# A change to a kernel

A Trainium2 kernel in Tile. Each change is traced through the code before it is run; then its result is given, and at the end why.

## The inputs

From the reference program:

~~~python
kernel_name = 'mk_adj_preln_d2_adj_512_5e125e'
~~~

The reference program's inputs, by name, type and shape:

~~~text
x: float32 [128, 128, 512]
adj: float32 [128, 128, 128]
L0_gnn_W1: float32 [1024, 512]
L0_gnn_b1: float32 [1024]
L0_gnn_gamma: float32 [1024]
L0_gnn_beta: float32 [1024]
L0_gnn_W2: float32 [512, 1024]
L0_gnn_b2: float32 [512]
L1_gnn_W: float32 [512, 1024]
~~~

## The kernel

This version passes the check below.

~~~python
from contextlib import ExitStack
import concourse.bass as bass
import concourse.tile as tile
from concourse import mybir
from concourse._compat import with_exitstack
FP = mybir.dt.float32
AF = mybir.ActivationFunctionType
ALU = mybir.AluOpType
AX = mybir.AxisListType
PSUM = bass.MemoryType.PSUM
DRAM = bass.MemoryType.DRAM
EPS_LN = 1e-5
EPS_DEG = 1e-6
TINY = 1.1754943508222875e-38
@with_exitstack
def gnn_kernel(
    ctx: ExitStack,
    tc: tile.TileContext,
    x: bass.AP,
    adj: bass.AP,
    w1t: bass.AP,
    b1: bass.AP,
    gamma: bass.AP,
    beta: bass.AP,
    w2t: bass.AP,
    b2: bass.AP,
    wt: bass.AP,
    out: bass.AP,
):
    nc = tc.nc
    N, C, D = x.shape
    DH = w1t.shape[1]
    P = 128
    KD, KH = D // P, DH // P
    assert C == P and D == 512 and DH == 2 * D
    const = ctx.enter_context(tc.tile_pool(name="const", bufs=1))
    pool = ctx.enter_context(tc.tile_pool(name="pool", bufs=2))
    dram = ctx.enter_context(tc.tile_pool(name="dram", bufs=3, space=DRAM))
    psum = ctx.enter_context(tc.tile_pool(name="psum", bufs=7, space=PSUM))
    psmall = ctx.enter_context(tc.tile_pool(name="psmall", bufs=1, space=PSUM))
    def bank(name):
        return psum.tile([P, 512], FP, tag="ps", name=name)
    X, ADJ, ADJB = {}, {}, {}
    B = 32
    Q = P // B
    def load_blocks(dst, src):
        for j in range(Q):
            nc.sync.dma_start(
                out=dst[B * j : B * (j + 1), :].rearrange("b (i a) -> b i a", a=B),
                in_=src.rearrange("(i b) (j a) -> j b i a", b=B, a=B)[j],
            )
    def spread_blocks(dst, src, width, tag):
        K = width // P
        t = pool.tile([P, width], FP, tag=tag + "bt", name="bt")
        nc.vector.transpose(t, src)
        d = dram.tile([P, width], FP, tag=tag + "d", name="scratch")
        nc.sync.dma_start(out=d, in_=t)
        for jj in range(Q):
            for i in range(Q):
                nc.sync.dma_start(
                    out=dst[B * jj : B * (jj + 1), :, B * i : B * (i + 1)],
                    in_=d[B * i : B * (i + 1)].rearrange("a (j k b) -> j a k b", j=Q, k=K)[jj],
                )
    def load(b):
        X[b] = pool.tile([P, D], FP, tag="x", name="x_t", bufs=5)
        ADJ[b] = pool.tile([P, P], FP, tag="adj", name="adj_t", bufs=4)
        ADJB[b] = pool.tile([P, P], FP, tag="adjb", name="adjb", bufs=4)
        nc.sync.dma_start(out=ADJ[b], in_=adj[b])
        load_blocks(ADJB[b], adj[b])
        nc.sync.dma_start(out=X[b], in_=x[b])
    w1 = const.tile([P, KD, DH], FP, name="w1")
    w2 = const.tile([P, KH, D], FP, name="w2")
    w3 = const.tile([P, 2 * KD, D], FP, name="w3")
    b1_bc = const.tile([P, DH], FP, name="b1_bc")
    b2_bc = const.tile([P, D], FP, name="b2_bc")
    gb = const.tile([P, 2, KH], FP, name="gb")
    nc.scalar.dma_start(out=w1, in_=w1t.rearrange("(k p) h -> p k h", p=P))
    nc.scalar.dma_start(out=b1_bc, in_=b1.partition_broadcast(P))
    for jj in range(Q):
        part = slice(B * jj, B * (jj + 1))
        for i, v in enumerate((gamma, beta)):
            src = v.rearrange("(l a) (j h) -> j a h l", a=B, j=Q)[jj]
            for h in range(2):
                nc.gpsimd.dma_start(out=gb[part, i, 4 * h : 4 * h + 4], in_=src[:, h, :])
        nc.gpsimd.dma_start(out=w2[part], in_=w2t.rearrange("(j k a) o -> j a k o", j=Q, a=B)[jj])
    nc.gpsimd.dma_start(out=b2_bc, in_=b2.partition_broadcast(P))
    for jj in range(Q):
        nc.gpsimd.dma_start(out=w3[B * jj : B * (jj + 1), :KD, :],
                            in_=wt[:D].rearrange("(j k a) o -> j a k o", j=Q, a=B)[jj])
    nc.gpsimd.dma_start(out=w3[:, KD:, :], in_=wt[D:].rearrange("(k p) o -> p k o", p=P))
    eps = const.tile([P, 1], FP, name="eps")
    nc.vector.memset(eps, EPS_LN)
    betas = const.tile([P, KH, P], FP, name="betas")
    c0 = const.tile([P, D], FP, name="c0")
    def prepare_w2():
        nc.vector.tensor_copy(betas, gb[:, 1, :].unsqueeze(2).to_broadcast([P, KH, P]))
        pc = bank("pc")
        for k in range(KH):
            nc.tensor.matmul(pc, betas[:, k, :], w2[:, k, :], start=(k == 0), stop=(k == KH - 1))
        nc.vector.tensor_copy(c0, pc)
        for k in range(KH):
            nc.vector.tensor_scalar(w2[:, k, :], w2[:, k, :], gb[:, 0, k : k + 1], None, ALU.mult)
    def ln_stats(src, width, tag):
        st = pool.tile([P, width // 512, 6], FP, tag=tag + "st", name="st")
        for i in range(width // 512):
            nc.vector.bn_stats(st[:, i, :], src[:, i * 512 : (i + 1) * 512])
        mv = pool.tile([P, 2], FP, tag=tag + "mv", name="mv", bufs=3)
        nc.vector.bn_aggr(mv, st.rearrange("p i s -> p (i s)"))
        sd = pool.tile([P, 1], FP, tag=tag + "sd", name="sd", bufs=3)
        nc.scalar.activation(sd, mv[:, 1:2], AF.Sqrt, bias=eps)
        return mv, sd
    def ln_scale(mv, sd, tag):
        rs = pool.tile([P, 2], FP, tag=tag + "rs", name="rs", bufs=3)
        nc.vector.reciprocal(rs[:, 0:1], sd)
        nc.vector.scalar_tensor_tensor(rs[:, 1:2], mv[:, 0:1], -1.0, rs[:, 0:1], ALU.mult, ALU.mult)
        return rs
    def ln_relu(dst, src, mv, sd, tag):
        rs = ln_scale(mv, sd, tag)
        nc.scalar.activation(dst, src, AF.Relu, bias=rs[:, 1:2], scale=rs[:, 0:1])
    ST1, ST2, ST3 = {}, {}, {}
    HT, ANB, ANT, SB, S, DN = ({} for _ in range(6))
    H0, XB, Z1, R, NT, G, X1, H3, H3T, AGT = ({} for _ in range(10))
    def stats_and_incidence(b):
        ST1[b] = ln_stats(X[b], D, "l1")
        a = ADJ.pop(b)
        deg = pool.tile([P, 1], FP, tag="deg", name="deg")
        nc.vector.tensor_reduce(deg, a, AX.X, ALU.add)
        rdeg = pool.tile([P, 1], FP, tag="rdeg", name="rdeg")
        nc.vector.tensor_scalar(rdeg, deg, EPS_DEG, None, ALU.max)
        nc.vector.reciprocal(rdeg, rdeg)
        an = pool.tile([P, P], FP, tag="an", name="an")
        nc.vector.tensor_scalar(an, a, rdeg, None, ALU.mult)
        d = dram.tile([P, P], FP, tag="and", name="an_scratch")
        nc.sync.dma_start(out=d, in_=an)
        ANB[b] = pool.tile([P, P], FP, tag="anb", name="anb")
        load_blocks(ANB[b], d)
        at = pool.tile([P, P], FP, tag="adjt", name="adjt")
        nc.vector.transpose(at, ADJB.pop(b))
        HT[b] = pool.tile([P, P], FP, tag="ht", name="ht", bufs=3)
        cnt = pool.tile([P, 1], FP, tag="cnt", name="cnt")
        nc.vector.tensor_scalar(HT[b], at, 0.0, None, ALU.not_equal, ALU.add, accum_out=cnt)
        be = pool.tile([P, 1], FP, tag="be", name="be")
        nc.vector.tensor_scalar(be, cnt, 1.0, None, ALU.max)
        nc.vector.reciprocal(be, be)
        SB[b] = pool.tile([P, P + 1], FP, tag="sb", name="sb", bufs=3)
        nc.vector.tensor_scalar(SB[b][:, :P], HT[b], be, None, ALU.mult)
        nc.vector.tensor_copy(SB[b][:, P : P + 1], at[:, 0:1])
    def norm_and_transposes(b):
        H0[b] = pool.tile([P, D], FP, tag="h0", name="h0", bufs=4)
        ln_relu(H0[b], X[b], *ST1.pop(b), "l1")
        ANT[b] = pool.tile([P, P], FP, tag="ant", name="ant", bufs=13)
        nc.vector.transpose(ANT[b], ANB.pop(b))
        XB[b] = pool.tile([P, D], FP, tag="xb", name="xb", bufs=11)
        nc.gpsimd.tensor_tensor(XB[b], X.pop(b), H0[b], ALU.add)
    def node_matrix(b):
        ps = psmall.tile([P, P + 1], FP, tag="ps_s", name="ps_s")
        nc.tensor.matmul(ps, HT.pop(b), SB.pop(b), start=True, stop=True)
        S[b] = pool.tile([P, P], FP, tag="s", name="s", bufs=11)
        nc.scalar.activation(S[b], ps[:, :P], AF.Copy)
        dn = pool.tile([P, 1], FP, tag="dn", name="dn")
        nc.vector.tensor_copy(dn, ps[:, P : P + 1])
        inv = pool.tile([P, 1], FP, tag="inv", name="inv")
        nc.vector.tensor_scalar(inv, dn, TINY, None, ALU.max)
        nc.vector.reciprocal(inv, inv)
        DN[b] = pool.tile([P, 1], FP, tag="dinv", name="dinv", bufs=11)
        nc.vector.scalar_tensor_tensor(DN[b], dn, 0.0, inv, ALU.is_gt, ALU.mult)
    def conv1_nodes(b):
        pz = bank("pz1")
        h = H0.pop(b)
        for k in range(KD):
            nc.tensor.matmul(pz[:, k * P : (k + 1) * P], h[:, k * P : (k + 1) * P], S[b],
                             start=True, stop=True)
        Z1[b] = pool.tile([P, KD, P], FP, tag="z1", name="z1")
        nc.scalar.activation(Z1[b].rearrange("p k c -> p (k c)"), pz, AF.Copy)
    def conv1_weights(b):
        z = Z1.pop(b)
        R[b] = pool.tile([P, DH], FP, tag="r", name="r", bufs=4)
        for j in range(DH // 512):
            cols = slice(j * 512, (j + 1) * 512)
            po = bank("po1")
            for k in range(KD):
                nc.tensor.matmul(po, z[:, k, :], w1[:, k, cols], start=(k == 0), stop=(k == KD - 1))
            nc.vector.scalar_tensor_tensor(R[b][:, cols], po, DN[b], b1_bc[:, cols], ALU.mult, ALU.add)
        nc.scalar.activation(R[b], R[b], AF.Relu)
    def inner_stats(b):
        ST2[b] = ln_stats(R[b], DH, "l2")
    def inner_norm(b):
        mv, sd = ST2.pop(b)
        rs = pool.tile([P, 1], FP, tag="l2rs", name="l2rs")
        nc.vector.reciprocal(rs, sd)
        nc.vector.tensor_scalar(R[b], R[b], mv[:, 0:1], rs, ALU.subtract, ALU.mult)
    def inner_transposes(b):
        NT[b] = pool.tile([P, KH, P], FP, tag="nt", name="nt", bufs=3)
        spread_blocks(NT[b], R.pop(b), DH, "n")
    def conv2_weights(b):
        n = NT.pop(b)
        pg = bank("pg")
        for k in range(KH):
            nc.tensor.matmul(pg, n[:, k, :], w2[:, k, :], start=(k == 0), stop=(k == KH - 1))
        G[b] = pool.tile([P, D], FP, tag="g", name="g")
        nc.vector.tensor_tensor(G[b], pg, c0, ALU.add)
        nc.gpsimd.tensor_tensor(XB[b], XB[b], b2_bc, ALU.add)
    def conv2_nodes(b):
        py = bank("py")
        nc.tensor.matmul(py, S.pop(b), G.pop(b), start=True, stop=True)
        X1[b] = pool.tile([P, D], FP, tag="x1", name="x1", bufs=5)
        nc.vector.scalar_tensor_tensor(X1[b], py, DN.pop(b), XB.pop(b), ALU.mult, ALU.add)
        ST3[b] = ln_stats(X1[b], D, "l3")
    def norm_layer1(b):
        H3[b] = pool.tile([P, D], FP, tag="h3", name="h3", bufs=3)
        ln_relu(H3[b], X1[b], *ST3.pop(b), "l3")
        H3T[b] = pool.tile([P, KD, P], FP, tag="h3t", name="h3t", bufs=4)
        spread_blocks(H3T[b], H3[b], D, "h")
    def aggregate(b):
        h, an = H3.pop(b), ANT.pop(b)
        pa = bank("pag")
        for k in range(KD):
            nc.tensor.matmul(pa[:, k * P : (k + 1) * P], h[:, k * P : (k + 1) * P], an,
                             start=True, stop=True)
        AGT[b] = pool.tile([P, KD, P], FP, tag="agt", name="agt")
        nc.scalar.activation(AGT[b].rearrange("p k c -> p (k c)"), pa, AF.Copy)
    def finish(b):
        h, g = H3T.pop(b), AGT.pop(b)
        po = bank("po2")
        for k in range(2 * KD):
            lhs = h[:, k, :] if k < KD else g[:, k - KD, :]
            nc.tensor.matmul(po, lhs, w3[:, k, :], start=(k == 0), stop=(k == 2 * KD - 1))
        o = pool.tile([P, D], FP, tag="o", name="o", bufs=3)
        nc.vector.scalar_tensor_tensor(o, po, 0.0, X1.pop(b), ALU.max, ALU.add)
        nc.sync.dma_start(out=out[b], in_=o)
    ahead = 2
    stages = [
        (0, load),
        (ahead, stats_and_incidence),
        (ahead + 1, norm_and_transposes),
        (ahead + 2, node_matrix),
        (ahead + 3, conv1_nodes),
        (ahead + 4, conv1_weights),
        (ahead + 5, inner_stats),
        (ahead + 6, inner_norm),
        (ahead + 7, inner_transposes),
        (ahead + 9, conv2_weights),
        (ahead + 10, conv2_nodes),
        (ahead + 11, norm_layer1),
        (ahead + 12, aggregate),
        (ahead + 13, finish),
    ]
    for t in range(N + stages[-1][0]):
        if t == ahead + 5:
            prepare_w2()
        if t < N:
            load(t)
        for lag, stage in reversed(stages[1:]):
            if 0 <= t - lag < N:
                stage(t - lag)
_OUT = ((128, 128, 512), "float32")
def kernel(x, adj, L0_gnn_W1, L0_gnn_b1, L0_gnn_gamma, L0_gnn_beta, L0_gnn_W2, L0_gnn_b2, L1_gnn_W):
    import numpy as np
    import concourse.bacc as bacc
    from concourse.bass_utils import run_bass_kernel_spmd
    given = {
        "x": np.asarray(x),
        "adj": np.asarray(adj),
        "w1t": np.asarray(L0_gnn_W1).T,
        "b1": np.asarray(L0_gnn_b1),
        "gamma": np.asarray(L0_gnn_gamma).reshape(-1, 128).T,
        "beta": np.asarray(L0_gnn_beta).reshape(-1, 128).T,
        "w2t": np.asarray(L0_gnn_W2).T,
        "b2": np.asarray(L0_gnn_b2),
        "wt": np.asarray(L1_gnn_W).T,
    }
    nc = bacc.Bacc("TRN2", target_bir_lowering=False, num_devices=1)
    arrays, args = {}, []
    for name, a in given.items():
        a = np.ascontiguousarray(a)
        arrays[f"in_{name}_dram"] = a
        args.append(nc.dram_tensor(f"in_{name}_dram", a.shape, mybir.dt.from_np(a.dtype), kind="ExternalInput").ap())
    shape, dtype = _OUT
    args.append(nc.dram_tensor("out_dram", shape, mybir.dt.from_np(np.dtype(dtype)), kind="ExternalOutput").ap())
    with tile.TileContext(nc) as tc:
        gnn_kernel(tc, *args)
    r = run_bass_kernel_spmd(nc, [arrays], core_ids=[0])
    return r.results[0]["out_dram"]
~~~

## The check

Each version is built for the chip and then run in the instruction-level simulator with its race detector on. The run must end, and the outputs must be finite and agree with the reference within bounds. A version can fail by a data race, a semaphore race, a deadlock, NaN or inf, wrong values, a read of memory that it has not written, or a refusal by the build. The simulator fills memory that was never written with NaN and refuses most reads of bytes that still belong to an earlier tile. Tile gives a tile its slot at its first write; tiles of one tag take their slots in the order in which the code first writes them, while other ready work may be reordered; a deadlock over slots is found when the kernel is built. The race detector takes semaphore waits and drains, with what follows from them, as order. Queue order serves between TensorE's matmuls and transposes, except in the row-tile case below; on another engine it does not order a compute instruction's write after an earlier compute instruction's read, whatever the distance. It also counts as data races, when nothing orders them, two engines on one PSUM bank and 32-partition quadrant, reads included; two matmuls from different row tiles of one tiling mode into one bank and quadrant; and two Pool instructions in which different Q7 cores both read or both write the same 16 partitions, the cores being counted from each operand's start partition. A wait on an engine's compute instruction covers its earlier compute instructions. Most reads of SBUF or PSUM bytes last written under another tensor's name are refused, padding included.

## Change 1, to the kernel above

~~~diff
--- before.py
+++ after.py
@@ -4,6 +4,7 @@
 from concourse import mybir
 from concourse._compat import with_exitstack
 FP = mybir.dt.float32
+FR = mybir.dt.float32r
 AF = mybir.ActivationFunctionType
 ALU = mybir.AluOpType
 AX = mybir.AxisListType
@@ -12,6 +13,8 @@
 EPS_LN = 1e-5
 EPS_DEG = 1e-6
 TINY = 1.1754943508222875e-38
+DOWN = 1.0 - 2.0**-13
+ONE_UP = 1.0 + 2.0**-12
 @with_exitstack
 def gnn_kernel(
     ctx: ExitStack,
@@ -31,228 +34,427 @@
     N, C, D = x.shape
     DH = w1t.shape[1]
     P = 128
+    B = 32
+    Q = P // B
     KD, KH = D // P, DH // P
     assert C == P and D == 512 and DH == 2 * D
+    ADD, SUB, MUL, MAX, AND = ALU.add, ALU.subtract, ALU.mult, ALU.max, ALU.bitwise_and
+    copy = nc.scalar.activation
     const = ctx.enter_context(tc.tile_pool(name="const", bufs=1))
-    pool = ctx.enter_context(tc.tile_pool(name="pool", bufs=2))
+    pool = ctx.enter_context(tc.tile_pool(name="pool", bufs=1))
     dram = ctx.enter_context(tc.tile_pool(name="dram", bufs=3, space=DRAM))
-    psum = ctx.enter_context(tc.tile_pool(name="psum", bufs=7, space=PSUM))
-    psmall = ctx.enter_context(tc.tile_pool(name="psmall", bufs=1, space=PSUM))
+    psum = ctx.enter_context(tc.tile_pool(name="psum", bufs=6, space=PSUM))
     def bank(name):
-        return psum.tile([P, 512], FP, tag="ps", name=name)
-    X, ADJ, ADJB = {}, {}, {}
-    B = 32
-    Q = P // B
+        return psum.tile([P, 512], FP, tag="w", name=name)
+    def small_bank(name):
+        return psum.tile([P, 512], FP, tag="n", name=name, bufs=2)
+    b1_bc = const.tile([P, DH], FP, name="b1_bc")
+    b2_bc = const.tile([P, D], FP, name="b2_bc")
+    c0 = const.tile([P, D], FP, name="c0")
+    gb = const.tile([P, 2, KH], FP, name="gb")
+    eps = const.tile([P, 1], FP, name="eps")
+    nc.vector.memset(eps, EPS_LN)
+    def parts(tag, k, n):
+        return {m: const.tile([P, k, n], FP, name=tag + m) for m in "hld"}
+    w1, w2, w3 = parts("w1", KD, DH), parts("w2", KH, D), parts("w3", KD, DH)
+    RAW = {}
+    def raw(key, tag, chunks):
+        RAW[key] = t = pool.tile([P, chunks, 512], FP, tag=tag, name="raw")
+        return t
+    def split_weight(w, key, ks, cols, eng):
+        h, l, d = (w[m][:, ks, cols].bitcast(FR) for m in "hld")
+        a = RAW.pop(key)
+        copy(h, a, AF.Copy, scale=DOWN)
+        eng.tensor_tensor(l, a, h, SUB)
+        copy(l, l, AF.Copy, scale=4096.0)
+        eng.tensor_tensor(d, l, h, SUB)
+    HALVES = slice(0, 512), slice(512, 1024)
+    PAIRS = tuple(slice(k, k + 2) for k in range(0, KH, 2))
+    def load_w1():
+        src = w1t.rearrange("(k p) h -> p k h", p=P)
+        for half in range(2):
+            for i in range(2):
+                t = raw((1, half, i), ("r", "t1", "t2", "t3")[2 * half + i], 2)
+                nc.scalar.dma_start(out=t, in_=src[:, PAIRS[i], HALVES[half]])
+    def split_w1():
+        for half in range(2):
+            for i in range(2):
+                split_weight(w1, (1, half, i), PAIRS[i], HALVES[half],
+                             (nc.vector, nc.gpsimd)[half * i])
+    W2_TILES = ((0, 2, "t1"), (2, 2, "t2"), (4, 2, "t3"), (6, 1, "h1"), (7, 1, "h2"))
+    def load_w2():
+        src = w2t.rearrange("(j k a) o -> j a k o", j=Q, a=B)
+        for k, n, tag in W2_TILES:
+            t = raw((2, k), tag, n)
+            for j in range(Q):
+                nc.sync.dma_start(out=t[B * j : B * (j + 1)], in_=src[j, :, k : k + n])
+    def scale_w2():
+        for k, n, _ in W2_TILES:
+            for i in range(n):
+                t = RAW[2, k][:, i, :]
+                copy(t, t, AF.Copy, scale=vector_of(1, k + i))
+    def split_w2():
+        for k, n, _ in W2_TILES:
+            split_weight(w2, (2, k), slice(k, k + n), slice(0, D), nc.vector)
+    ROUNDS = tuple(tuple((c // KD, c % KD) for c in range(3 * i, min(3 * i + 3, 2 * KD)))
+                   for i in range(3))
+    def load_w3(i):
+        src = wt.rearrange("(n j k a) o -> n j a k o", n=2, j=Q, a=B)
+        for (half, k), tag in zip(ROUNDS[i], ("h1", "h2", "h3")):
+            t = raw((3, half, k), tag, 1)
+            for j in range(Q):
+                nc.sync.dma_start(out=t[B * j : B * (j + 1), 0], in_=src[1 - half, j, :, k])
+    def split_w3(i):
+        for half, k in ROUNDS[i]:
+            split_weight(w3, (3, half, k), slice(k, k + 1), HALVES[half], nc.gpsimd)
+    def load_small():
+        for dst, src in ((b1_bc, b1), (b2_bc, b2)):
+            nc.sync.dma_start(out=dst, in_=src.partition_broadcast(P))
+        for j in range(Q):
+            for i, v in enumerate((beta, gamma)):
+                nc.sync.dma_start(
+                    out=gb[B * j : B * (j + 1), i].rearrange("a (l m) -> a l m", m=2),
+                    in_=v.rearrange("(l a) (j m) -> j a l m", a=B, j=Q)[j])
+    def vector_of(i, k):
+        c = 2 * (k % 4) + k // 4
+        return gb[:, i, c : c + 1]
+    def chunk_of_w2(k):
+        return RAW[2, k][:, 0, :] if k > 5 else RAW[2, k - k % 2][:, k % 2, :]
+    def beta_row():
+        acc = pool.tile([P, D], FP, tag="A", name="acc")
+        ones = pool.tile([P, P], FP, tag="ant", name="ones", bufs=4)
+        nc.gpsimd.memset(ones, 1.0)
+        part = pool.tile([P, D], FP, tag="hbt", name="part")
+        for k in range(KH):
+            t = part if k else acc
+            nc.gpsimd.tensor_scalar(t, chunk_of_w2(k), vector_of(0, k), None, MUL)
+            if k:
+                nc.gpsimd.tensor_tensor(acc, acc, part, ADD)
+        pc = small_bank("pc")
+        nc.tensor.matmul(pc, ones, acc, start=True, stop=True)
+        nc.vector.tensor_copy(c0, pc)
+    X, ADJ, ADJB, ANT = {}, {}, {}, {}
     def load_blocks(dst, src):
         for j in range(Q):
             nc.sync.dma_start(
-                out=dst[B * j : B * (j + 1), :].rearrange("b (i a) -> b i a", a=B),
+                out=dst[B * j : B * (j + 1)].rearrange("b (i a) -> b i a", a=B),
                 in_=src.rearrange("(i b) (j a) -> j b i a", b=B, a=B)[j],
             )
-    def spread_blocks(dst, src, width, tag):
-        K = width // P
-        t = pool.tile([P, width], FP, tag=tag + "bt", name="bt")
-        nc.vector.transpose(t, src)
-        d = dram.tile([P, width], FP, tag=tag + "d", name="scratch")
-        nc.sync.dma_start(out=d, in_=t)
-        for jj in range(Q):
-            for i in range(Q):
-                nc.sync.dma_start(
-                    out=dst[B * jj : B * (jj + 1), :, B * i : B * (i + 1)],
-                    in_=d[B * i : B * (i + 1)].rearrange("a (j k b) -> j a k b", j=Q, k=K)[jj],
-                )
-    def load(b):
-        X[b] = pool.tile([P, D], FP, tag="x", name="x_t", bufs=5)
-        ADJ[b] = pool.tile([P, P], FP, tag="adj", name="adj_t", bufs=4)
-        ADJB[b] = pool.tile([P, P], FP, tag="adjb", name="adjb", bufs=4)
-        nc.sync.dma_start(out=ADJ[b], in_=adj[b])
-        load_blocks(ADJB[b], adj[b])
-        nc.sync.dma_start(out=X[b], in_=x[b])
-    w1 = const.tile([P, KD, DH], FP, name="w1")
-    w2 = const.tile([P, KH, D], FP, name="w2")
-    w3 = const.tile([P, 2 * KD, D], FP, name="w3")
-    b1_bc = const.tile([P, DH], FP, name="b1_bc")
-    b2_bc = const.tile([P, D], FP, name="b2_bc")
-    gb = const.tile([P, 2, KH], FP, name="gb")
-    nc.scalar.dma_start(out=w1, in_=w1t.rearrange("(k p) h -> p k h", p=P))
-    nc.scalar.dma_start(out=b1_bc, in_=b1.partition_broadcast(P))
-    for jj in range(Q):
-        part = slice(B * jj, B * (jj + 1))
-        for i, v in enumerate((gamma, beta)):
-            src = v.rearrange("(l a) (j h) -> j a h l", a=B, j=Q)[jj]
-            for h in range(2):
-                nc.gpsimd.dma_start(out=gb[part, i, 4 * h : 4 * h + 4], in_=src[:, h, :])
-        nc.gpsimd.dma_start(out=w2[part], in_=w2t.rearrange("(j k a) o -> j a k o", j=Q, a=B)[jj])
-    nc.gpsimd.dma_start(out=b2_bc, in_=b2.partition_broadcast(P))
-    for jj in range(Q):
-        nc.gpsimd.dma_start(out=w3[B * jj : B * (jj + 1), :KD, :],
-                            in_=wt[:D].rearrange("(j k a) o -> j a k o", j=Q, a=B)[jj])
-    nc.gpsimd.dma_start(out=w3[:, KD:, :], in_=wt[D:].rearrange("(k p) o -> p k o", p=P))
-    eps = const.tile([P, 1], FP, name="eps")
-    nc.vector.memset(eps, EPS_LN)
-    betas = const.tile([P, KH, P], FP, name="betas")
-    c0 = const.tile([P, D], FP, name="c0")
-    def prepare_w2():
-        nc.vector.tensor_copy(betas, gb[:, 1, :].unsqueeze(2).to_broadcast([P, KH, P]))
-        pc = bank("pc")
-        for k in range(KH):
-            nc.tensor.matmul(pc, betas[:, k, :], w2[:, k, :], start=(k == 0), stop=(k == KH - 1))
-        nc.vector.tensor_copy(c0, pc)
-        for k in range(KH):
-            nc.vector.tensor_scalar(w2[:, k, :], w2[:, k, :], gb[:, 0, k : k + 1], None, ALU.mult)
-    def ln_stats(src, width, tag):
-        st = pool.tile([P, width // 512, 6], FP, tag=tag + "st", name="st")
-        for i in range(width // 512):
-            nc.vector.bn_stats(st[:, i, :], src[:, i * 512 : (i + 1) * 512])
-        mv = pool.tile([P, 2], FP, tag=tag + "mv", name="mv", bufs=3)
-        nc.vector.bn_aggr(mv, st.rearrange("p i s -> p (i s)"))
-        sd = pool.tile([P, 1], FP, tag=tag + "sd", name="sd", bufs=3)
-        nc.scalar.activation(sd, mv[:, 1:2], AF.Sqrt, bias=eps)
-        return mv, sd
-    def ln_scale(mv, sd, tag):
-        rs = pool.tile([P, 2], FP, tag=tag + "rs", name="rs", bufs=3)
-        nc.vector.reciprocal(rs[:, 0:1], sd)
-        nc.vector.scalar_tensor_tensor(rs[:, 1:2], mv[:, 0:1], -1.0, rs[:, 0:1], ALU.mult, ALU.mult)
-        return rs
-    def ln_relu(dst, src, mv, sd, tag):
-        rs = ln_scale(mv, sd, tag)
-        nc.scalar.activation(dst, src, AF.Relu, bias=rs[:, 1:2], scale=rs[:, 0:1])
-    ST1, ST2, ST3 = {}, {}, {}
-    HT, ANB, ANT, SB, S, DN = ({} for _ in range(6))
-    H0, XB, Z1, R, NT, G, X1, H3, H3T, AGT = ({} for _ in range(10))
-    def stats_and_incidence(b):
-        ST1[b] = ln_stats(X[b], D, "l1")
-        a = ADJ.pop(b)
-        deg = pool.tile([P, 1], FP, tag="deg", name="deg")
-        nc.vector.tensor_reduce(deg, a, AX.X, ALU.add)
-        rdeg = pool.tile([P, 1], FP, tag="rdeg", name="rdeg")
-        nc.vector.tensor_scalar(rdeg, deg, EPS_DEG, None, ALU.max)
-        nc.vector.reciprocal(rdeg, rdeg)
-        an = pool.tile([P, P], FP, tag="an", name="an")
-        nc.vector.tensor_scalar(an, a, rdeg, None, ALU.mult)
-        d = dram.tile([P, P], FP, tag="and", name="an_scratch")
-        nc.sync.dma_start(out=d, in_=an)
-        ANB[b] = pool.tile([P, P], FP, tag="anb", name="anb")
-        load_blocks(ANB[b], d)
-        at = pool.tile([P, P], FP, tag="adjt", name="adjt")
-        nc.vector.transpose(at, ADJB.pop(b))
-        HT[b] = pool.tile([P, P], FP, tag="ht", name="ht", bufs=3)
-        cnt = pool.tile([P, 1], FP, tag="cnt", name="cnt")
-        nc.vector.tensor_scalar(HT[b], at, 0.0, None, ALU.not_equal, ALU.add, accum_out=cnt)
-        be = pool.tile([P, 1], FP, tag="be", name="be")
-        nc.vector.tensor_scalar(be, cnt, 1.0, None, ALU.max)
-        nc.vector.reciprocal(be, be)
-        SB[b] = pool.tile([P, P + 1], FP, tag="sb", name="sb", bufs=3)
-        nc.vector.tensor_scalar(SB[b][:, :P], HT[b], be, None, ALU.mult)
-        nc.vector.tensor_copy(SB[b][:, P : P + 1], at[:, 0:1])
-    def norm_and_transposes(b):
-        H0[b] = pool.tile([P, D], FP, tag="h0", name="h0", bufs=4)
-        ln_relu(H0[b], X[b], *ST1.pop(b), "l1")
-        ANT[b] = pool.tile([P, P], FP, tag="ant", name="ant", bufs=13)
-        nc.vector.transpose(ANT[b], ANB.pop(b))
-        XB[b] = pool.tile([P, D], FP, tag="xb", name="xb", bufs=11)
-        nc.gpsimd.tensor_tensor(XB[b], X.pop(b), H0[b], ALU.add)
-    def node_matrix(b):
-        ps = psmall.tile([P, P + 1], FP, tag="ps_s", name="ps_s")
-        nc.tensor.matmul(ps, HT.pop(b), SB.pop(b), start=True, stop=True)
-        S[b] = pool.tile([P, P], FP, tag="s", name="s", bufs=11)
-        nc.scalar.activation(S[b], ps[:, :P], AF.Copy)
-        dn = pool.tile([P, 1], FP, tag="dn", name="dn")
-        nc.vector.tensor_copy(dn, ps[:, P : P + 1])
-        inv = pool.tile([P, 1], FP, tag="inv", name="inv")
-        nc.vector.tensor_scalar(inv, dn, TINY, None, ALU.max)
+    def load_x(g):
+        X[g] = pool.tile([P, D], FP, tag="x", name="x_t", bufs=6)
+        nc.sync.dma_start(out=X[g], in_=x[g])
+    def load_adj(g):
+        ADJ[g] = pool.tile([P, P], FP, tag="adj", name="adj_t")
+        nc.sync.dma_start(out=ADJ[g], in_=adj[g])
+    def load_adjb(g):
+        ADJB[g] = pool.tile([P, P], FP, tag="adjb", name="adjb", bufs=2)
+        load_blocks(ADJB[g], adj[g])
+    NM, SD, RS = {}, {}, {}
+    def centre(key, sums, width):
+        NM[key] = nm = pool.tile([P, 1], FP, tag=f"nm{key[0]}", name="nm", bufs=2)
+        copy(nm, sums, AF.Copy, scale=-1.0 / width)
+    def spread(key, src, junk, width):
+        ss = pool.tile([P, 1], FP, tag=f"ss{key[0]}", name="ss", bufs=2)
+        copy(junk, src, AF.Square, bias=NM[key], accum_out=ss)
+        SD[key] = sd = pool.tile([P, 1], FP, tag=f"sd{key[0]}", name="sd", bufs=2)
+        copy(sd, ss, AF.Sqrt, bias=eps, scale=1.0 / width)
+    def sums(key, src, junk, width, func=AF.Identity):
+        sm = pool.tile([P, 1], FP, tag=f"sm{key[0]}", name="sm", bufs=2)
+        copy(junk, src, func, accum_out=sm)
+        centre(key, sm, width)
+    def scales(g, kind):
+        key = kind, g
+        RS[key] = rs = pool.tile([P, 2], FP, tag=f"rs{kind}", name="rs", bufs=2)
+        nc.vector.reciprocal(rs[:, 0:1], SD.pop(key))
+        nc.vector.tensor_tensor(rs[:, 1:2], NM.pop(key), rs[:, 0:1], MUL)
+    def normalise(key, dst, src, func):
+        rs = RS.pop(key)
+        copy(dst, src, func, bias=rs[:, 1:2], scale=rs[:, 0:1])
+    SB, HT, S, DN, H0, Z, PZ = ({} for _ in range(7))
+    def mean_operator(g):
+        a = ADJ.pop(g)
+        deg = pool.tile([P, 1], FP, tag="deg", name="deg", bufs=2)
+        nc.vector.tensor_reduce(deg, a, AX.X, ADD)
+        nc.vector.tensor_scalar(deg, deg, EPS_DEG, None, MAX)
+        nc.vector.reciprocal(deg, deg)
+        nc.vector.tensor_scalar(a, a, deg, None, MUL)
+        ADJ[g] = a
+    def mean_out(g):
+        ANT[g] = trip_out(ADJ.pop(g), "an")
+    def mean_in(g):
+        d = ANT[g]
+        ANT[g] = pool.tile([P, P], FP, tag="anb", name="anb")
+        load_blocks(ANT[g], d)
+    def mean_transpose(g):
+        anb = ANT[g]
+        ANT[g] = pool.tile([P, P], FP, tag="ant", name="ant", bufs=4)
+        nc.vector.transpose(ANT[g], anb)
+    def incidence(g):
+        HT[g] = at = pool.tile([P, P], FP, tag="ht", name="adjt")
+        nc.vector.transpose(at, ADJB.pop(g))
+        SB[g] = sb = pool.tile([P, P + 1], FP, tag="sb", name="sb")
+        nc.vector.tensor_copy(sb[:, P : P + 1], at[:, 0:1])
+        nc.vector.tensor_scalar(at, at, 0.0, None, ALU.not_equal)
+        cnt = pool.tile([P, 1], FP, tag="cnt", name="cnt", bufs=2)
+        nc.vector.tensor_reduce(cnt, at, AX.X, ADD)
+        nc.vector.tensor_scalar(cnt, cnt, 1.0, None, MAX)
+        nc.vector.reciprocal(cnt, cnt)
+        nc.vector.tensor_scalar(sb[:, :P], at, cnt, None, MUL)
+    def node_matrix(g):
+        ps = small_bank("ps_s")
+        nc.tensor.matmul(ps[:, : P + 1], HT.pop(g), SB.pop(g), start=True, stop=True)
+        S[g] = pool.tile([P, P], FP, tag="s", name="s", bufs=4)
+        copy(S[g], ps[:, :P], AF.Copy)
+        inv = pool.tile([P, 1], FP, tag="inv", name="inv", bufs=2)
+        w = ps[:, P : P + 1]
+        nc.vector.tensor_scalar(inv, w, TINY, None, MAX)
         nc.vector.reciprocal(inv, inv)
-        DN[b] = pool.tile([P, 1], FP, tag="dinv", name="dinv", bufs=11)
-        nc.vector.scalar_tensor_tensor(DN[b], dn, 0.0, inv, ALU.is_gt, ALU.mult)
-    def conv1_nodes(b):
-        pz = bank("pz1")
-        h = H0.pop(b)
+        DN[g] = dn = pool.tile([P, 2], FP, tag="dinv", name="dinv", bufs=6)
+        nc.vector.scalar_tensor_tensor(dn[:, 0:1], w, 0.0, inv, ALU.is_gt, MUL)
+        nc.vector.tensor_scalar(dn[:, 1:2], dn[:, 0:1], ONE_UP, None, MUL)
+    def x_sums(g):
+        H0[g] = pool.tile([P, D], FP, tag="B", name="h0")
+        sums((1, g), X[g], H0[g], D)
+        spread((1, g), X[g], H0[g], D)
+    def x_norm(g):
+        normalise((1, g), H0[g], X[g], AF.Relu)
+    def residual(g):
+        nc.gpsimd.tensor_tensor(X[g], X[g], H0[g], ADD)
+        nc.gpsimd.tensor_tensor(X[g], X[g], b2_bc, ADD)
+    def conv1_nodes(g):
+        PZ[g] = z = small_bank("pz")
         for k in range(KD):
-            nc.tensor.matmul(pz[:, k * P : (k + 1) * P], h[:, k * P : (k + 1) * P], S[b],
+            nc.tensor.matmul(z[:, k * P : (k + 1) * P], H0[g][:, k * P : (k + 1) * P], S[g],
                              start=True, stop=True)
-        Z1[b] = pool.tile([P, KD, P], FP, tag="z1", name="z1")
-        nc.scalar.activation(Z1[b].rearrange("p k c -> p (k c)"), pz, AF.Copy)
-    def conv1_weights(b):
-        z = Z1.pop(b)
-        R[b] = pool.tile([P, DH], FP, tag="r", name="r", bufs=4)
-        for j in range(DH // 512):
-            cols = slice(j * 512, (j + 1) * 512)
-            po = bank("po1")
-            for k in range(KD):
-                nc.tensor.matmul(po, z[:, k, :], w1[:, k, cols], start=(k == 0), stop=(k == KD - 1))
-            nc.vector.scalar_tensor_tensor(R[b][:, cols], po, DN[b], b1_bc[:, cols], ALU.mult, ALU.add)
-        nc.scalar.activation(R[b], R[b], AF.Relu)
-    def inner_stats(b):
-        ST2[b] = ln_stats(R[b], DH, "l2")
-    def inner_norm(b):
-        mv, sd = ST2.pop(b)
-        rs = pool.tile([P, 1], FP, tag="l2rs", name="l2rs")
-        nc.vector.reciprocal(rs, sd)
-        nc.vector.tensor_scalar(R[b], R[b], mv[:, 0:1], rs, ALU.subtract, ALU.mult)
-    def inner_transposes(b):
-        NT[b] = pool.tile([P, KH, P], FP, tag="nt", name="nt", bufs=3)
-        spread_blocks(NT[b], R.pop(b), DH, "n")
-    def conv2_weights(b):
-        n = NT.pop(b)
-        pg = bank("pg")
-        for k in range(KH):
-            nc.tensor.matmul(pg, n[:, k, :], w2[:, k, :], start=(k == 0), stop=(k == KH - 1))
-        G[b] = pool.tile([P, D], FP, tag="g", name="g")
-        nc.vector.tensor_tensor(G[b], pg, c0, ALU.add)
-        nc.gpsimd.tensor_tensor(XB[b], XB[b], b2_bc, ALU.add)
-    def conv2_nodes(b):
-        py = bank("py")
-        nc.tensor.matmul(py, S.pop(b), G.pop(b), start=True, stop=True)
-        X1[b] = pool.tile([P, D], FP, tag="x1", name="x1", bufs=5)
-        nc.vector.scalar_tensor_tensor(X1[b], py, DN.pop(b), XB.pop(b), ALU.mult, ALU.add)
-        ST3[b] = ln_stats(X1[b], D, "l3")
-    def norm_layer1(b):
-        H3[b] = pool.tile([P, D], FP, tag="h3", name="h3", bufs=3)
-        ln_relu(H3[b], X1[b], *ST3.pop(b), "l3")
-        H3T[b] = pool.tile([P, KD, P], FP, tag="h3t", name="h3t", bufs=4)
-        spread_blocks(H3T[b], H3[b], D, "h")
-    def aggregate(b):
-        h, an = H3.pop(b), ANT.pop(b)
-        pa = bank("pag")
-        for k in range(KD):
-            nc.tensor.matmul(pa[:, k * P : (k + 1) * P], h[:, k * P : (k + 1) * P], an,
-                             start=True, stop=True)
-        AGT[b] = pool.tile([P, KD, P], FP, tag="agt", name="agt")
-        nc.scalar.activation(AGT[b].rearrange("p k c -> p (k c)"), pa, AF.Copy)
-    def finish(b):
-        h, g = H3T.pop(b), AGT.pop(b)
-        po = bank("po2")
-        for k in range(2 * KD):
-            lhs = h[:, k, :] if k < KD else g[:, k - KD, :]
-            nc.tensor.matmul(po, lhs, w3[:, k, :], start=(k == 0), stop=(k == 2 * KD - 1))
-        o = pool.tile([P, D], FP, tag="o", name="o", bufs=3)
-        nc.vector.scalar_tensor_tensor(o, po, 0.0, X1.pop(b), ALU.max, ALU.add)
-        nc.sync.dma_start(out=out[b], in_=o)
-    ahead = 2
-    stages = [
-        (0, load),
-        (ahead, stats_and_incidence),
-        (ahead + 1, norm_and_transposes),
-        (ahead + 2, node_matrix),
-        (ahead + 3, conv1_nodes),
-        (ahead + 4, conv1_weights),
-        (ahead + 5, inner_stats),
-        (ahead + 6, inner_norm),
-        (ahead + 7, inner_transposes),
-        (ahead + 9, conv2_weights),
-        (ahead + 10, conv2_nodes),
-        (ahead + 11, norm_layer1),
-        (ahead + 12, aggregate),
-        (ahead + 13, finish),
-    ]
-    for t in range(N + stages[-1][0]):
-        if t == ahead + 5:
-            prepare_w2()
-        if t < N:
-            load(t)
-        for lag, stage in reversed(stages[1:]):
-            if 0 <= t - lag < N:
-                stage(t - lag)
+    def conv1_high(g):
+        Z[g] = z = pool.tile([P, 3, KD, P], FP, tag="z", name="z")
+        h, l, d = (z[:, i].rearrange("p k c -> p (k c)").bitcast(FR) for i in range(3))
+        pz = PZ.pop(g)
+        copy(h, pz, AF.Copy, scale=DOWN)
+        def low():
+            nc.vector.tensor_tensor(l, pz, h, SUB)
+        def rest():
+            nc.vector.scalar_tensor_tensor(d, h, 2.0**-12, l, MUL, SUB)
+        PZ[g] = low, rest
+    def conv1_low(g):
+        PZ[g][0]()
+    def conv1_rest(g):
+        PZ.pop(g)[1]()
+        z = Z[g].bitcast(FR)
+        Z[g] = [lambda k, i=i: z[:, i, k, :] for i in range(3)]
+    def product(left, w, kk, cols, main=None, name="p"):
+        wr = [w[m].bitcast(FR) for m in "hld"]
+        pm, pd = bank(name + "m"), bank(name + "d")
+        for i in range(2):
+            for k in range(kk):
+                nc.tensor.matmul(pm, left[i](k), wr[i][:, k, cols], start=(i == 0 and k == 0),
+                                 stop=(i == 1 and k == kk - 1))
+        main(pm)
+        for k in range(kk):
+            nc.tensor.matmul(pd, left[2](k), wr[2][:, k, cols], start=(k == 0),
+                             stop=(k == kk - 1), skip_group_check=True)
+        return pd
+    R, PR, NT, N_LEFT, G, PG, PY, H3, H3T, H_LEFT, GB, PB, OP = ({} for _ in range(13))
+    def conv1_weights(g, half):
+        if half == 0:
+            R[g] = pool.tile([P, DH], FP, tag="r", name="r")
+        cols = HALVES[half]
+        r, dn = R[g][:, cols], DN[g]
+        PR[g, half] = product(Z[g], w1, KD, cols,
+                              lambda pm: copy(r, pm, AF.Copy, scale=dn[:, 1:2]), "r")
+    def conv1_out(g, half):
+        cols = HALVES[half]
+        r, dn = R[g][:, cols], DN[g]
+        nc.vector.scalar_tensor_tensor(r, PR.pop((g, half)), dn[:, 0:1], r, MUL, ADD)
+        nc.gpsimd.tensor_tensor(r, r, b1_bc[:, cols], ADD)
+    def inner_sums(g):
+        sums((2, g), R[g], R[g], DH, AF.Relu)
+        spread((2, g), R[g], pool.tile([P, DH], mybir.dt.bfloat16, tag="hbt", name="junk"), DH)
+    def inner_norm(g):
+        normalise((2, g), R[g], R[g], AF.Identity)
+    def trip_out(src, name):
+        d = dram.tile(list(src.shape), FP, tag=name + "d", name=name + "_scratch")
+        nc.sync.dma_start(out=d, in_=src)
+        return d
+    def trip_in(d, tag, name):
+        width = d.shape[1]
+        t = pool.tile([P, Q, width // P, B], FP, tag=tag, name=name + "b")
+        for j in range(Q):
+            nc.sync.dma_start(out=t[B * j : B * (j + 1)].rearrange("b i k a -> b i (k a)"),
+                              in_=d.rearrange("(i b) (j e) -> j b i e", b=B, j=Q)[j])
+        return t
+    def turned(t, tag, name):
+        nt = pool.tile([P, t.shape[2], P], FP, tag=tag, name=name + "t")
+        nc.vector.transpose(nt.rearrange("p k (i b) -> p k i b", b=B),
+                            t.rearrange("p i k a -> p k i a"))
+        return nt
+    def inner_out(g):
+        NT[g] = trip_out(R.pop(g), "n")
+    def inner_in(g):
+        NT[g] = trip_in(NT[g], "t2", "n")
+    SPLIT = {}
+    def split_high(key, a, tags):
+        h, l, d = ([list(a.shape), FP, tag, key[0] + m] for tag, m in zip(tags, "hld"))
+        def part(shape, dtype, tag, name):
+            return pool.tile(shape, dtype, tag=tag, name=name).bitcast(FR)
+        h = part(*h)
+        copy(h, a, AF.Copy, scale=DOWN)
+        def low():
+            SPLIT[key] = part(*l)
+            nc.gpsimd.tensor_tensor(SPLIT[key], a, h, SUB)
+        def rest():
+            low = SPLIT.pop(key)
+            t = part(*d)
+            nc.vector.scalar_tensor_tensor(t, h, 2.0**-12, low, MUL, SUB)
+            return [lambda k, v=v: v[:, k, :] for v in (h, low, t)]
+        return low, rest
+    def inner_turn(g):
+        NT[g] = turned(NT[g], "t1", "n")
+    def inner_high(g):
+        NT[g] = split_high(("n", g), NT[g], ("t3", "t2", "t1"))
+    def inner_low(g):
+        NT[g][0]()
+    def inner_rest(g):
+        N_LEFT[g] = NT.pop(g)[1]()
+    def conv2_weights(g):
+        G[g] = t = pool.tile([P, D], FP, tag="A", name="g")
+        PG[g] = product(N_LEFT.pop(g), w2, KH, slice(0, D),
+                        lambda pm: copy(t, pm, AF.Copy, scale=ONE_UP), "g")
+    def conv2_weights_out(g):
+        nc.vector.tensor_tensor(G[g], PG.pop(g), G[g], ADD)
+    def conv2_bias(g):
+        nc.gpsimd.tensor_tensor(G[g], G[g], c0, ADD)
+    def conv2_nodes(g):
+        PY[g] = py = small_bank("py")
+        nc.tensor.matmul(py, S.pop(g), G.pop(g), start=True, stop=True)
+    def conv2_out(g):
+        nc.vector.scalar_tensor_tensor(X[g], PY.pop(g), DN.pop(g)[:, 0:1], X[g], MUL, ADD)
+    def layer1_sums(g):
+        H3[g] = pool.tile([P, D], FP, tag="A", name="h3")
+        sums((3, g), X[g], H3[g], D)
+        spread((3, g), X[g], H3[g], D)
+    def layer1_norm(g):
+        normalise((3, g), H3[g], X[g], AF.Relu)
+    def layer1_trip_out(g):
+        H3T[g] = trip_out(H3.pop(g), "h")
+    def layer1_trip_in(g):
+        H3T[g] = trip_in(H3T[g], "hbt", "h")
+    def layer1_turn(g):
+        H3T[g] = turned(H3T[g], "h1", "h")
+    def layer1_high(g):
+        H3T[g] = split_high(("h", g), H3T[g], ("h2", "h3", "h1"))
+    def layer1_low(g):
+        H3T[g][0]()
+    def layer1_rest(g):
+        H_LEFT[g] = H3T.pop(g)[1]()
+    def layer1_mean(g):
+        GB[g] = t = pool.tile([P, D], FP, tag="B", name="gb_t")
+        PB[g] = product(H_LEFT[g], w3, KD, slice(0, 512),
+                        lambda pm: copy(t, pm, AF.Copy, scale=ONE_UP), "b")
+    def layer1_mean_out(g):
+        nc.vector.tensor_tensor(GB[g], PB.pop(g), GB[g], ADD)
+    def layer1_self(g):
+        o = pool.tile([P, D], FP, tag="A", name="o")
+        OP[g] = o, product(H_LEFT.pop(g), w3, KD, slice(512, 1024),
+                           lambda pm: copy(o, pm, AF.Copy, scale=ONE_UP), "a")
+    def aggregate(g):
+        nc.tensor.matmul(OP[g][1], ANT.pop(g), GB.pop(g), start=False, stop=True,
+                         skip_group_check=True)
+    def finish(g):
+        o, pd = OP.pop(g)
+        nc.vector.tensor_tensor(o, pd, o, ADD)
+        nc.vector.scalar_tensor_tensor(X[g], o, 0.0, X[g], MAX, ADD)
+        nc.sync.dma_start(out=out[g], in_=X.pop(g))
+    def step(s):
+        def do(f, g, *a):
+            if 0 <= g < N:
+                f(g, *a)
+        do(load_x, s + 2)
+        do(load_adjb, s + 3)
+        do(load_adj, s)
+        do(conv2_bias, s - 2)
+        do(residual, s + 1)
+        do(layer1_rest, s - 3)
+        do(conv1_weights, s, 0)
+        do(inner_turn, s - 1)
+        do(conv1_out, s, 0)
+        do(inner_high, s - 1)
+        do(inner_low, s - 1)
+        do(conv2_nodes, s - 2)
+        do(conv2_out, s - 2)
+        do(mean_operator, s)
+        do(mean_out, s)
+        do(conv1_weights, s, 1)
+        do(conv1_out, s, 1)
+        do(conv1_nodes, s + 1)
+        do(layer1_sums, s - 2)
+        do(scales, s - 2, 3)
+        do(conv1_high, s + 1)
+        do(layer1_norm, s - 2)
+        do(layer1_trip_out, s - 2)
+        do(mean_in, s)
+        do(inner_rest, s - 1)
+        do(conv1_low, s + 1)
+        do(layer1_mean, s - 3)
+        do(layer1_mean_out, s - 3)
+        do(conv1_rest, s + 1)
+        do(inner_sums, s)
+        do(layer1_self, s - 3)
+        do(scales, s, 2)
+        do(inner_norm, s)
+        do(layer1_trip_in, s - 2)
+        do(inner_out, s)
+        do(aggregate, s - 3)
+        do(finish, s - 3)
+        do(x_sums, s + 2)
+        do(incidence, s + 2)
+        do(scales, s + 2, 1)
+        do(x_norm, s + 2)
+        do(conv2_weights, s - 1)
+        do(layer1_turn, s - 2)
+        do(layer1_high, s - 2)
+        do(layer1_low, s - 2)
+        do(mean_transpose, s)
+        do(inner_in, s)
+        do(conv2_weights_out, s - 1)
+        do(node_matrix, s + 2)
+    with tc.manual_schedule():
+        load_w1()
+        load_x(0)
+        load_adjb(0)
+        load_x(1)
+        load_adjb(1)
+        load_small()
+        for g in range(2):
+            incidence(g)
+            node_matrix(g)
+        x_sums(0)
+        scales(0, 1)
+        x_norm(0)
+        conv1_nodes(0)
+        conv1_high(0)
+        conv1_low(0)
+        conv1_rest(0)
+        residual(0)
+        x_sums(1)
+        scales(1, 1)
+        x_norm(1)
+        split_w1()
+        load_adjb(2)
+        load_w2()
+        beta_row()
+        step(0)
+        scale_w2()
+        split_w2()
+        load_w3(0)
+        split_w3(0)
+        step(1)
+        load_w3(1)
+        split_w3(1)
+        load_w3(2)
+        split_w3(2)
+        for s in range(2, N + 3):
+            step(s)
 _OUT = ((128, 128, 512), "float32")
 def kernel(x, adj, L0_gnn_W1, L0_gnn_b1, L0_gnn_gamma, L0_gnn_beta, L0_gnn_W2, L0_gnn_b2, L1_gnn_W):
     import numpy as np
~~~

### Trace

1. The diff, hunk by hunk.
   - Constants: `FR` (float32r), `DOWN`, `ONE_UP`.
   - Pools: `pool` goes to bufs=1; PSUM becomes tag `w` with 6 slots and tag `n` with 2. `psmall` goes.
   - Weights: each of w1, w2, w3 becomes three tiles h, l, d, filled through `raw` tiles in tags r, t1, t2, t3, h1, h2, h3.
   - `beta_row` replaces the `betas` matmuls. `trip_out`, `trip_in` and `turned` replace `spread_blocks`.
   - Statistics move to ScalarE `accum_out`; products become float32r pairs `pm`, `pd`.
   - Layer 1 multiplies by w3 before `aggregate`, which adds into the `a` product's `pd`.
   - The body runs under `tc.manual_schedule()` with `step(s)`, s = 0..130.

2. SBUF bytes per partition. Const: three weights of 3 * 16384 give 147456; b1_bc 4096, b2_bc 2048, c0 2048, gb 64, eps 32; sum 155744. Pool: r, t1, t2, t3 16384; h1, h2, h3 6144; A, B, hbt 6144; x 6 * 2048 = 12288; z 6144; ant 2048; s 2048; adj 512; adjb 1024; ht 512; sb 544; anb 512; statistics 15 tags * 64 = 960; deg, cnt, inv 192; dinv 192. Sum 55648. The total is 211392. The Trainium skill's SBUF page gives about 208 KiB, so about 1,400 bytes remain.

3. PSUM: 6 + 2 = 8 banks. Order in `n` within a step: `py`(s-2), `pz`(s+1), `ps_s`(s+2). Each is read before the second later allocation. In `w`, ten allocations per step; `PR` is read by `conv1_out` at once, and the `a` pair's `pd` is read by `finish` before `conv2_weights` takes two more. No more than two pairs are live.

4. Is the split algebra right? With e = 2^-12: pm = zh·wh + zl·wl', where wl' = wl/e; pd = (e·zh - zl)(wl' - wh) = zh·wl - e·zh·wh - zl·wl' + zl·wh. Then pm(1+e) + pd = zh·wh + zl·wl + zh·wl + zl·wh. `ONE_UP` supplies 1+e, and `dn[:, 1:2]` carries it in conv1, while `pd` gets `dn[:, 0:1]`. The sum is the full product. The float32r operands are all written through `bitcast(FR)` views.

5. Layout. `trip_in` puts feature j*(width/4) + k*32 + a in group j, with node i*32 + b on partition 32j+b. `turned` leaves partition 32j+a, free (k, i, b). w2 and w3 load as `(j k a) o`, the same mapping. For gb, f = (2j+m)*128 + l*32 + a gives k = 4m+l and column 2l+m, which is `2 * (k % 4) + k // 4`. Index 0 is beta and 1 is gamma, as `vector_of` uses them. `beta_row` reads the raw chunks before `scale_w2` changes them, and ones.T @ acc sums the partitions: c0 is right. `src[1 - half]` gives half 0 the mean weights and half 1 the self weights.

6. `aggregate` uses `start=False` on the bank whose bits the three-part product's last chain set. The first matmul of `pd` had start, nothing else writes that bank, and `stop` has no effect on the bits per the Trainium skill's PSUM page. It adds to the self term. An @ (h W) equals (An @ h) W, so the value stands.

7. Slots at a middle step s = 10.
   - x: tiles 7..12 live when `load_x(12)` writes; exactly 6, and X[6] ended at step 9.
   - s: at `node_matrix(12)`, 12, 11, 10, 9 live; S[8] ended in `conv2_nodes(8)`. Four.
   - ant: 10, 9, 8 live after `aggregate(7)`.
   - adjb: `load_adjb(13)` beside 12, two.
   - A: G[8], then H3[8], then o[7], then G[9]; each last read precedes the next write.
   - B: H0[11] ends at `conv1_nodes(11)`, GB[7] at `aggregate(7)`, then H0[12].
   - z: Z[10] ends at the half 1 product, before `conv1_high(11)`.
   - t2: turned away, then `l`, read by `conv2_weights(9)`, then `inner_in(10)`. t1 and t3 likewise. h1, h2, h3 end at `layer1_self(7)` before `layer1_turn(8)`.
   - hbt: bf16 junk, then trip-in, turned before the next step.

8. First trip. `load_w2` puts chunks 2, 3 in t2. `step(0)` reaches `do(inner_in, s)`, whose `trip_in(NT[0], "t2", "n")` wants t2, while `scale_w2` and `split_w2`, written later, still read RAW (2,2). Does this close a cycle? The waiting instructions are DMAs on the sync queue. The release needs ScalarE copies and VectorE subtractions of `split_w2`. Those need the w2 loads, issued on sync earlier, and `gb`, also earlier. The VectorE and ScalarE work between them (`node_matrix(2)`) needs nothing from `inner_in(0)`. The next sync DMAs are `load_w3(0)`, not needed by `split_w2`. Each queue in its own order therefore makes progress; only a demand that slots be taken in one global written order would stop it, and the printed lines do not show that demand.

9. Other raw tags: r and t1..t3 are freed by `split_w1` before R[0] and `load_w2`. Each `load_w3(i)` follows the preceding split, and `layer1_turn(0)` comes in step 2. `ones` takes one of four ant slots; acc ends before G[0].

10. Operand legality. GpSimd takes only SBUF operands: `inner_low` reads t1 and t3, `split_weight` raw tiles. PSUM reads are on VectorE and ScalarE, at most one PSUM tensor each: `conv1_low` reads pz and SBUF h, `finish` reads pd and SBUF o. `load_blocks` writes all of adjb; `trip_in` all 128 partitions; `sb` all 129 columns. The centred variance uses NM = -mean as bias, and rs[:, 1] = -mean·rs.

11. Last trip: s = 130 runs `finish(127)` only among the tail stages; X[127] has been held since step 125. Prologue loads x 0, 1 and adjb 0..2; step 0 continues at 2 and 3, with no gap.

12. Weighing. Values, layouts, banks and space close. The riskiest access is the step 0 write of t2, closed by `split_w2` needing nothing that the sync queue issues after it. A build that fixes one global order would stop there with a slot deadlock; that remains the main doubt. The forecast is a pass.

Verdict before the run: it passes the check (chance of passing: 66 in 100).

### Result

The version passed the check.

## Why change 1 passed

A near version deadlocked:

~~~text
DeadlockException: Deadlock detected!
Tile part_241 (needed by I-243, InstTensorScalarPtr from kernel.py::130) is waiting for a slot of tag 'B' of pool 'pool' (bufs=1); all of that tag's slots are held by h0_179.
If the tiles on a line above must be live at the same time, raise bufs= for their tag or give some of them another tag.
  line 482, in kernel: with tile.TileContext(nc) as tc:
~~~

From that version to this one:

~~~diff
--- before.py
+++ after.py
@@ -125,5 +125,5 @@
         ones = pool.tile([P, P], FP, tag="ant", name="ones", bufs=4)
         nc.gpsimd.memset(ones, 1.0)
-        part = pool.tile([P, D], FP, tag="B", name="part")
+        part = pool.tile([P, D], FP, tag="hbt", name="part")
         for k in range(KH):
             t = part if k else acc
~~~

The tightest place is `beta_row`, traced between `x_norm(1)` and `step(0)` under `tc.manual_schedule()`. At that point `H0[1]` holds the only slot of tag `B`. Its last readers, `do(residual, s + 1)` and `do(conv1_nodes, s + 1)`, stand later, in `step(0)`.

The passing line is `part = pool.tile([P, D], FP, tag="hbt", name="part")`. No earlier tile uses `hbt`. The next one, the bf16 `junk` of `inner_sums(0)`, is written after `beta_row` has made its last read of `part`.

With `tag="B"` the build stopped: `part_241`, needed by I-243 (InstTensorScalarPtr), waits for the slot held by `h0_179`. That is likely `H0[1]`, since the readers of `H0[0]` all stand earlier. The write of `part` is a `nc.gpsimd.tensor_scalar`, and the release needs `residual(1)`, later on the same GpSimd queue. `conv1_nodes(1)` also stands behind the `pc` matmul, which needs `acc`. The wait closes on itself.

The deciding rule comes from the message and the code order: with the written order kept, a slot's release must not depend on work queued behind its waiter. `inner_in(0)` also waits for `t2` with its readers written later. It passes, because those readers are on ScalarE and VectorE and need nothing that the sync queue issues afterwards.

On a chip. No chip run of this version is shown, and a pass in the simulator leaves that open.

The trace in hindsight. The forecast rested on step 8, whose per-queue argument for `t2` is sound and is the right test. It was never applied to `part`. Step 9 covers `ones` and `acc` but skips `part`, and step 7 follows `B` and `hbt` only at a middle step. The place where the near version failed was therefore left unchecked.

Step 11 is false: "runs `finish(127)` only among the tail stages". At s = 130 six stages run for graph 127: `layer1_rest`, `layer1_mean`, `layer1_mean_out`, `layer1_self`, `aggregate` and `finish`.

The space sum recounts to 211392 bytes, about 1,400 below the limit of about 212,800. The result settles the doubt of steps 8 and 12: the build accepts the `t2` wait. That doubt rested on unprinted scheduler behaviour.

To carry over. When setup code under a fixed schedule borrows a one-slot tag, list the current holder's remaining readers and check that none is queued behind the borrower's first write, on its own engine or through what depends on it.
